# A change to a kernel

A Trainium2 kernel in Tile for eight cores. Each change is traced through the code before it is run; then its result is given, and at the end why.

## The inputs

From the reference program:

~~~python
kernel_name = 'mk_prb_d1_jaxref_r8_455eb1'
~~~

The reference program's inputs, by name, type and shape, before any split over the cores:

~~~text
L0_attn_hidden_states: bfloat16 [1, 1024, 512]
L0_attn_in_proj_w: bfloat16 [18560, 512]
L0_attn_conv_w: bfloat16 [10240, 1, 4]
L0_attn_conv_b: bfloat16 [10240]
L0_attn_dt_bias: bfloat16 [128]
L0_attn_A_log: bfloat16 [128]
L0_attn_D: bfloat16 [128]
L0_attn_norm_w: bfloat16 [8192]
L0_attn_out_proj_w: bfloat16 [512, 8192]
L0_ffn_c1_w: bfloat16 [16, 512]
L0_ffn_c2_w: bfloat16 [1792, 16]
L0_ffn_w1: bfloat16 [1792, 512]
L0_ffn_w2t: bfloat16 [1792, 512]
~~~

## The kernel

This version passes the check below.

~~~python
import concourse.bass as bass
import concourse.tile as tile
from concourse import mybir
from concourse.kernels.custom_comms.mesh import (
    tile_mesh_allgather_device,
    tile_mesh_reducescatter_device,
)
ALL8 = ("core_a", "core_b", "hbm")
BF = mybir.dt.bfloat16
F32 = mybir.dt.float32
ACT = mybir.ActivationFunctionType
ALU = mybir.AluOpType
AX = mybir.AxisListType
P = 128
HID = 512
T = 1024
NC_ = T // P
KK = HID // P
H = 16
HD = 64
DIN = 8192
GRP = 1024
INT = 224
PIECES = (2, 2, 2, 2)
LOOK = 2
GLOOK = 2
def input_shard_spec():
    return {
        "L0_attn_dt_bias": (ALL8,),
        "L0_attn_A_log": (ALL8,),
        "L0_attn_D": (ALL8,),
        "L0_attn_norm_w": (ALL8,),
        "L0_attn_out_proj_w": (None, ALL8),
        "L0_ffn_c2_w": (ALL8, None),
        "L0_ffn_w1": (ALL8, None),
        "L0_ffn_w2t": (ALL8, None),
    }
def kernel(tc, ins, outs):
    nc = tc.nc
    x_d = ins["L0_attn_hidden_states"]
    w_d = ins["L0_attn_in_proj_w"]
    cw_d = ins["L0_attn_conv_w"]
    cb_d = ins["L0_attn_conv_b"]
    out = outs[0]
    pid = nc.sync.partition_id()
    with (
        tc.sbuf_pool(name="const", bufs=1) as cst,
        tc.sbuf_pool(name="raw", bufs=1) as rawp,
        tc.sbuf_pool(name="work", bufs=2) as wk,
        tc.psum_pool(name="ps", bufs=2) as ps,
    ):
        def psA(shape, name, dt=F32):
            return ps.tile(shape, dt, name=name, tag="A", bufs=3)
        def psY(shape, name):
            return ps.tile(shape, F32, name=name, tag="Y", bufs=3)
        def psT(shape, name, dt=BF):
            return ps.tile(shape, dt, name=name, tag="T", bufs=2)
        def r2(shape, name):
            return rawp.tile(shape, BF, name=name, tag="r2", bufs=8)
        ET = mybir.EngineType
        with tc.manual_schedule(engines={ET.SP, ET.Activation}):
            nc.scalar.preload_act_table_set("natural_log_exp_and_others")
            xin = []
            def load_x(g, eng):
                t_ = wk.tile([P, 2, HID], BF, name="xin", tag="xin", bufs=4)
                eng.dma_start(out=t_[:], in_=x_d[0, g * 2 * P:(g + 1) * 2 * P, :].rearrange("(c p) k -> p c k", p=P))
                xin.append(t_)
            load_x(0, nc.scalar)
            load_x(1, nc.scalar)
            wdc = rawp.tile([32, HID], BF, name="wdc")
            wb = r2([P, 2, HID], "wb")
            wxT = cst.tile([P, KK, GRP], BF, name="wxT")
            for k in range(KK):
                nc.sync.dma_start_transpose(out=wxT[:, k, :], in_=w_d[bass.ds(pid * GRP + DIN, GRP), k * P:(k + 1) * P])
            load_x(2, nc.sync)
            load_x(3, nc.sync)
            for i in range(2):
                nc.sync.dma_start(out=wb[:, i, :], in_=w_d[bass.ds(pid * P + (2 * DIN + 1024 * i), P), :])
            nc.sync.dma_start(out=wdc[0:16, :], in_=w_d[bass.ds(pid * H + (2 * DIN + 2048), H), :])
            nc.sync.dma_start(out=wdc[16:32, :], in_=ins["L0_ffn_c1_w"][:, :])
            cwx = cst.tile([P, 8, 4], BF, name="cwx")
            cwb = cst.tile([P, 2, 4], BF, name="cwb")
            cbb = cst.tile([P, 2], BF, name="cbb")
            cbx = cst.tile([P, 8], BF, name="cbx")
            wgT = cst.tile([P, KK, GRP], BF, name="wgT")
            wbT = cst.tile([P, KK, 2, P], BF, name="wbT")
            nc.sync.dma_start(
                out=cwx[:],
                in_=cw_d[bass.ds(pid * GRP, GRP), 0, :].rearrange("(p q) k -> p q k", q=8),
            )
            nc.sync.dma_start(out=cbx[:], in_=cb_d[bass.ds(pid * GRP, GRP)].rearrange("(p q) -> p q", q=8))
            for i in range(2):
                nc.sync.dma_start(out=cwb[:, i, :], in_=cw_d[bass.ds(pid * P + (DIN + 1024 * i), P), 0, :])
                nc.sync.dma_start(out=cbb[:, i:i + 1], in_=cb_d[bass.ds(pid * P + (DIN + 1024 * i), P)].unsqueeze(1))
            for i in range(2):
                nc.sync.dma_start_transpose(out=wbT[:, :, i, :], in_=wb[:, i, :])
            c2 = rawp.tile([112, 2, 2, 16], BF, name="c2")
            for i in range(2):
                nc.sync.dma_start(out=c2[:, :, i, :], in_=ins["L0_ffn_c2_w"].rearrange("(q p) k -> p q k", q=2))
        w1T = cst.tile([P, KK, INT], BF, name="w1T")
        w2 = cst.tile([112, 2, HID], BF, name="w2")
        wo = [r2([P, GRP], "wo") for _ in range(4)]
        xres = cst.tile([P, NC_, HID // 8], BF, name="xres")
        nw = cst.tile([P, 8], BF, name="nw")
        def late_loads():
            for k in range(KK):
                nc.sync.dma_start_transpose(out=wgT[:, k, :], in_=w_d[bass.ds(pid * GRP, GRP), k * P:(k + 1) * P])
            for k in range(KK):
                nc.sync.dma_start_transpose(out=w1T[:, k, :], in_=ins["L0_ffn_w1"][:, k * P:(k + 1) * P])
            nc.sync.dma_start(out=w2[:], in_=ins["L0_ffn_w2t"].rearrange("(q p) k -> p q k", q=2))
            for mb in range(4):
                nc.sync.dma_start(out=wo[mb][:], in_=ins["L0_attn_out_proj_w"][mb * P:(mb + 1) * P, :])
            nc.sync.dma_start(out=xres[:], in_=x_d[0, :, bass.ds(pid * (HID // 8), HID // 8)].rearrange("(c p) k -> p c k", p=P))
            nc.sync.dma_start(out=nw[:], in_=ins["L0_attn_norm_w"].rearrange("(p q) -> p q", q=8))
        with tc.manual_schedule(engines={ET.Pool, ET.DVE}):
            onesf = cst.tile([P, P], F32, name="onesf")
            nc.vector.memset(onesf[:], 1.0)
            onesb = cst.tile([P, P], BF, name="onesb")
            nc.vector.memset(onesb[:], 1.0)
            def tri(name, cmp, base, pat, mult, src, dt_):
                f = cst.tile([P, P], dt_, name=name)
                nc.gpsimd.affine_select(out=f[:], in_=src[:], compare_op=cmp, fill=0.0,
                                        base=base, pattern=[[pat, P]], channel_multiplier=mult)
                return f
            ident = tri("identb", ALU.is_equal, 0, -1, 1, onesb, BF)
            alog = cst.tile([P, H], BF, name="alog")
            dtb = cst.tile([P, H], BF, name="dtb")
            dD = cst.tile([P, H], BF, name="dD")
            for t_, nm in ((dtb, "L0_attn_dt_bias"), (alog, "L0_attn_A_log"), (dD, "L0_attn_D")):
                nc.gpsimd.dma_start(out=t_[:], in_=ins[nm][:].unsqueeze(0).broadcast_to([P, H]))
            le_f = tri("lef", ALU.is_ge, 0, 1, -1, onesf, F32)
            le_b = tri("leb", ALU.is_ge, 0, 1, -1, onesb, BF)
            gt_f = tri("gtf", ALU.is_gt, 0, -1, 1, onesf, F32)
            gt_b = tri("gtb", ALU.is_gt, 0, -1, 1, onesb, BF)
            mhalf = cst.tile([P, 2], F32, name="mhalf")
            nc.gpsimd.memset(mhalf[:, 0:1], -0.5)
            nc.gpsimd.memset(mhalf[:, 1:2], 0.5)
            eps = cst.tile([P, 1], F32, name="eps")
            nc.vector.memset(eps[:], 1e-5)
            leE = cst.tile([P, P, H], BF, name="leE")
            nc.gpsimd.tensor_copy(out=leE[:], in_=le_b[:].unsqueeze(2).broadcast_to([P, P, H]))
        def cp(eng, out, in_):
            if eng is nc.scalar:
                nc.scalar.copy(out=out, in_=in_)
            else:
                eng.tensor_copy(out=out, in_=in_)
        def transpose_group(srcs, dst, width=P, eng=None, rows=P, psum=None):
            n = len(srcs)
            pt = (psum or psT)([P, n, width], "ptr", BF)
            for i, s in enumerate(srcs):
                nc.tensor.transpose(pt[0:rows, i, :], s, ident[0:s.shape[0], 0:s.shape[0]])
            cp(eng or nc.vector, dst, pt[0:rows])
        xnT = cst.tile([P, NC_, KK, P], BF, name="xnT")
        mvs = cst.tile([P, 2, 4, 2], F32, name="mvs")
        rss = cst.tile([P, 2, 4], F32, name="rss")
        nmean = cst.tile([P, 3], F32, name="nmean")
        def ln_stats(c):
            st = wk.tile([P, 6], F32, name="st")
            nc.vector.bn_stats(out=st[:], in_=xin[c // 2][:, c % 2, :])
            nc.vector.bn_aggr(out=mvs[:, c // 4, c % 4, :], in_=st[:])
        def ln_stats_act(c):
            x_ = xin[c // 2][:, c % 2, :]
            junk = wk.tile([P, GRP], BF, name="sq", bufs=1)
            nc.scalar.activation(out=junk[:, 0:HID], in_=x_, func=ACT.Copy, accum_out=nmean[:, 0:1])
            nc.scalar.activation(out=nmean[:, 1:2], in_=nmean[:, 0:1], func=ACT.Copy, scale=-1.0 / HID)
            nc.scalar.activation(out=junk[:, HID:GRP], in_=x_, func=ACT.Square, bias=nmean[:, 1:2],
                                 accum_out=nmean[:, 2:3])
            r = rss[:, c // 4, c % 4:c % 4 + 1]
            nc.scalar.activation(out=r, in_=nmean[:, 2:3], func=ACT.Ln, scale=1.0 / HID, bias=eps[:])
            nc.scalar.activation(out=r, in_=r, func=ACT.Exp, scale=-0.5)
        def ln_rstd(c, n=2):
            r = rss[:, c // 4, c % 4:c % 4 + n]
            nc.scalar.activation(out=r, in_=mvs[:, c // 4, c % 4:c % 4 + n, 1], func=ACT.Ln, bias=eps[:])
            nc.scalar.activation(out=r, in_=r, func=ACT.Exp, scale=-0.5)
        def ln_apply(c, mean=None):
            xn = xin[c // 2][:, c % 2, :]
            nc.vector.tensor_scalar(out=xn, in0=xn, scalar1=mvs[:, c // 4, c % 4, 0:1] if mean is None else mean,
                                    scalar2=rss[:, c // 4, c % 4:c % 4 + 1],
                                    op0=ALU.subtract if mean is None else ALU.add, op1=ALU.mult)
        def ln_trans(c, eng=nc.scalar, psum=None):
            xn = xin[c // 2][:, c % 2, :]
            transpose_group([xn[:, k * P:(k + 1) * P] for k in range(KK)],
                            xnT[:, c], eng=eng, psum=psum)
        def ln_trans_dma(g):
            nc.sync.dma_start_transpose(out=xnT[:, 2 * g:2 * g + 2].rearrange("p c k t -> p (c k) t"),
                                        in_=xin[g][:].rearrange("p c k -> p (c k)"))
        wdcT = cst.tile([P, KK, 32], BF, name="wdcT")
        PAD = 3
        bpre = cst.tile([P, 2, PAD + T], BF, name="bpre")
        nc.vector.memset(bpre[:, :, 0:PAD], 0.0)
        xpre = cst.tile([P, 2, 8 * (PAD + 512)], BF, name="xpre")
        def xp(q, th, a=0, b=PAD + 512):
            return xpre[:, th, q * (PAD + 512) + a:q * (PAD + 512) + b]
        nc.vector.memset(xpre[:, 0, :].rearrange("p (q t) -> p q t", q=8)[:, :, 0:PAD], 0.0)
        cwxf = cst.tile([P, 8, 4], F32, name="cwxf")
        cwbf = cst.tile([P, 2, 4], F32, name="cwbf")
        cbxf = cst.tile([P, 8], F32, name="cbxf")
        dgb = cst.tile([P, 2, 4, P], BF, name="dgb")
        BCT = cst.tile([P, 2, T], BF, name="BCT")
        Btok = cst.tile([P, NC_, P], BF, name="Btok")
        nc.vector.memset(dgb[:, 0], 0.0)
        def warm(n):
            wt = psY([P, 512], "warm")
            for _ in range(n):
                nc.tensor.matmul(wt[:], onesb[:], dgb[:, 0].rearrange("p k f -> p (k f)"), start=True, stop=True)
        def proj1(dst, lhs, th, eng):
            pp = psA([P, 512], "pp")
            for k in range(KK):
                nc.tensor.matmul(pp[:].rearrange("p (c t) -> p c t", c=4), lhs(k), xnT[:, th * 4:(th + 1) * 4, k, :],
                                 start=(k == 0), stop=(k == KK - 1))
            cp(eng, dst, pp[:])
        def proj_bc(i, th, eng):
            t0 = th * 512
            proj1(bpre[:, i, PAD + t0:PAD + t0 + 512], lambda k: wbT[:, k, i, :], th, eng)
        def proj_x(q, th, eng):
            proj1(xp(q, th, PAD), lambda k: wxT[:, k, :].rearrange("p (c q) -> p q c", q=8)[:, q, :], th, eng)
        z = cst.tile([P, NC_, H], F32, name="z")
        za = cst.tile([P, NC_, H], F32, name="za")
        dt = cst.tile([P, NC_, H], F32, name="dt")
        Ab = cst.tile([P, H], F32, name="Ab")
        a = cst.tile([P, NC_, H], F32, name="a")
        abf = cst.tile([P, NC_, H], BF, name="abf")
        edec = cst.tile([P, 3, NC_, H], F32, name="edec")
        uhl = cst.tile([P, NC_, 2, 16], BF, name="uhl")
        dtx = cst.tile([P, NC_, H, 8], BF, name="dtx")
        ex = cst.tile([P, NC_, H, 8], BF, name="ex")
        wx_ = cst.tile([P, NC_, H, 8], BF, name="wx_")
        sx = cst.tile([P, NC_, H, 8], BF, name="sx")
        dDx = cst.tile([P, H, 8], BF, name="dDx")
        zps = []
        def dt_proj():
            zp = psA([P, NC_, 32], "zp")
            zps.append(zp)
            for c in range(NC_):
                for k in range(KK):
                    nc.tensor.matmul(zp[:, c, :], xnT[:, c, k, :], wdcT[:, k, :],
                                     start=(k == 0), stop=(k == KK - 1))
        def dt_chain1():
            zp = zps[0]
            nc.vector.tensor_tensor(out=z[:], in0=zp[:, :, 0:16], in1=dtb[:].unsqueeze(1).broadcast_to([P, NC_, H]),
                                    op=ALU.add)
            nc.vector.scalar_tensor_tensor(out=za[:], in0=z[:], scalar=-1.0, in1=z[:], op0=ALU.mult, op1=ALU.min)
            nc.scalar.activation(out=Ab[:], in_=alog[:], func=ACT.Exp)
            nc.scalar.activation(out=za[:], in_=za[:], func=ACT.Exp)
            nc.scalar.activation(out=za[:], in_=za[:], func=ACT.Ln, bias=1.0)
            nc.vector.tensor_copy(out=uhl[:, :, 0, :], in_=zp[:, :, 16:32])
            nc.vector.tensor_tensor(out=uhl[:, :, 1, :], in0=zp[:, :, 16:32], in1=uhl[:, :, 0, :], op=ALU.subtract)
        def dt_chain2():
            nc.vector.scalar_tensor_tensor(out=dt[:], in0=z[:], scalar=0.0, in1=za[:], op0=ALU.max, op1=ALU.add)
            nc.vector.scalar_tensor_tensor(out=a[:], in0=dt[:], scalar=-1.0,
                                           in1=Ab[:].unsqueeze(1).broadcast_to([P, NC_, H]),
                                           op0=ALU.mult, op1=ALU.mult)
            nc.vector.tensor_copy(out=abf[:], in_=a[:])
        def decays():
            cums = psA([P, 3, NC_ * H], "cums")
            af = a[:].rearrange("p c h -> p (c h)")
            nc.tensor.matmul(cums[:, 0, :], le_f[:], af, start=True, stop=True)
            nc.tensor.matmul(cums[:, 1, :], gt_f[:], af, start=True, stop=True)
            nc.tensor.matmul(cums[:, 2, :], onesf[:], af, start=True, stop=True)
            nc.scalar.activation(out=edec[:].rearrange("p s c h -> p s (c h)"), in_=cums[:], func=ACT.Exp)
        def expand_dve():
            nc.vector.tensor_tensor(out=edec[:, 1], in0=edec[:, 1], in1=dt[:], op=ALU.mult)
        def expand():
            for t_, src in ((dtx, dt[:]), (ex, edec[:, 0]), (wx_, edec[:, 1]), (sx, edec[:, 2])):
                nc.gpsimd.tensor_copy(out=t_[:], in_=src.unsqueeze(3).broadcast_to([P, NC_, H, 8]))
            nc.gpsimd.tensor_copy(out=dDx[:], in_=dD[:].unsqueeze(2).broadcast_to([P, H, 8]))
        L = cst.tile([P, NC_, H, P], BF, name="L")
        Rs = {}
        def makeR(c, eng=nc.vector, n=1):
            R = wk.tile([P, P, H], BF, name="R", tag="r4", bufs=3)
            w = P // n
            for i in range(n):
                eng.tensor_tensor(out=R[:, i * w:(i + 1) * w], in0=leE[:, i * w:(i + 1) * w],
                                  in1=abf[:, c, :].unsqueeze(1).broadcast_to([P, w, H]), op=ALU.mult)
            Rs[c] = R
        def makeL(c, b):
            df = psY([P, 32, H], "df")
            nc.tensor.matmul(df[:].rearrange("p i h -> p (i h)"), gt_b[:],
                             Rs[c][:, b * 32:(b + 1) * 32, :].rearrange("p i h -> p (i h)"), start=True, stop=True)
            nc.scalar.activation(out=L[:, c, :, b * 32:(b + 1) * 32].rearrange("p h i -> p i h"),
                                 in_=df[:], func=ACT.Exp)
        def conv_consts(i):
            for t_, src in (((cwxf, cwx), (cbxf, cbx)), ((cwbf, cwb),))[i]:
                nc.vector.tensor_copy(out=t_[:], in_=src[:])
        def conv_diag_bc():
            for i in range(2):
                nc.gpsimd.tensor_tensor(out=dgb[:, i], in0=ident[:].unsqueeze(1).broadcast_to([P, 4, P]),
                                        in1=cwbf[:, i, :].unsqueeze(2).broadcast_to([P, 4, P]), op=ALU.mult)
        bcs = {}
        def conv_bc_pe(th, psum, parts=range(2)):
            t0 = th * 512
            for i in parts:
                pp = psum([P, 512], "pp")
                for k in range(4):
                    nc.tensor.matmul(pp[:], dgb[:, i, k, :], bpre[:, i, t0 + k:t0 + k + 512],
                                     start=(k == 0), stop=(k == 3))
                bcs[th, i] = pp
        def conv_bc_act(th):
            t0 = th * 512
            for i in range(2):
                nc.scalar.activation(out=BCT[:, i, t0:t0 + 512], in_=bcs[th, i][:], func=ACT.Silu, bias=cbb[:, i:i + 1])
        def b_trans(th):
            nc.sync.dma_start_transpose(out=Btok[:, th * 4:(th + 1) * 4, :], in_=BCT[:, 0, th * 512:(th + 1) * 512])
        def conv_x(q, th, eng=nc.vector):
            if th == 0:
                nc.gpsimd.tensor_copy(out=xp(q, 1, 0, PAD), in_=xp(q, 0, 512))
            if th == 0:
                ta, tb = (wk.tile([P, 2, 512], BF, name=n_) for n_ in ("y", "t1"))
            else:
                ta, tb = (wk.tile([P, 2, 512], BF, name=n_, tag="xin", bufs=4) for n_ in ("ta", "tb"))
            for k in range(4):
                one = dict(scalar2=cbxf[:, q:q + 1], op1=ALU.add) if k == 0 else dict(scalar2=None)
                eng.tensor_scalar(out=(ta if k < 2 else tb)[:, k % 2, :], in0=xp(q, th, k, k + 512),
                                  scalar1=cwxf[:, q, k:k + 1], op0=ALU.mult, **one)
            (nc.gpsimd if th == 0 and q in (4, 5) else eng).tensor_tensor(out=ta[:], in0=ta[:], in1=tb[:], op=ALU.add)
            nc.gpsimd.tensor_tensor(out=xp(q, th, PAD), in0=ta[:, 0, :], in1=ta[:, 1, :], op=ALU.add)
        xtall = cst.tile([P, NC_, 8, P], BF, name="xtall")
        xts = [xtall[:, c].rearrange("p q (h d) -> p q h d", h=H) for c in range(NC_)]
        xcs = [wxT[:].rearrange("p c (q d) -> p c q d", q=8),
               xpre[:, 0, 0:4 * GRP].rearrange("p (c q d) -> p c q d", c=4, q=8)]
        dgx = {}
        NQ = 4
        def silu_x(q, th, src):
            nc.scalar.activation(out=xcs[th][:, :, q, :], in_=src, func=ACT.Silu, bias=cbx[:, q:q + 1])
        def conv_silu(c, th, nq=8):
            src = xpre[:, th, :].rearrange("p (q t) -> p q t", q=8)[:, 0:nq, PAD + c * P:PAD + (c + 1) * P]
            nc.scalar.activation(out=xcs[th][:, c, 0:nq, :], in_=src, func=ACT.Silu)
        def conv_diag(q):
            if q % 2 == 0:
                dgx[q // 2] = wk.tile([P, 2, 4, P], BF, name="dgx", tag="xin", bufs=4)
            nc.gpsimd.tensor_tensor(out=dgx[q // 2][:, q % 2], in0=ident[:].unsqueeze(1).broadcast_to([P, 4, P]),
                                    in1=cwxf[:, q, :].unsqueeze(2).broadcast_to([P, 4, P]), op=ALU.mult)
        def conv_pe(q, th):
            pp = psA([P, 4, P], "pp")
            for k in range(4):
                nc.tensor.matmul(pp[:].rearrange("p c d -> p (c d)"), dgx[q // 2][:, q % 2, k, :],
                                 xp(q, th, k, k + 512), start=(k == 0), stop=(k == 3))
            silu_x(q, th, pp[:])
        def x_trans(th, cs=range(4)):
            for c in cs:
                nc.sync.dma_start_transpose(out=xtall[:, th * 4 + c], in_=xcs[th][:, c].rearrange("p q d -> p (q d)"))
        uT = cst.tile([P, 2, P], BF, name="uT")
        c2T = cst.tile([P, 2, 112], BF, name="c2T")
        c2r = rawp.tile([112, 2, 4, 32], BF, name="c2r")
        woT = cst.tile([P, 8, HID], BF, name="woT")
        nwf = cst.tile([P, 8], F32, name="nwf")
        def ffn_weights():
            nc.sync.dma_start_transpose(out=uT[:], in_=uhl[:].rearrange("p c i k -> p (c i k)"))
            transpose_group([c2r[:, q].rearrange("p r k -> p (r k)") for q in range(2)], c2T[:], width=112)
        def c2_repeat():
            for q in range(2):
                nc.gpsimd.tensor_copy(out=c2r[:, q], in_=c2[:, q].rearrange("p i k -> p (i k)").unsqueeze(1)
                                      .broadcast_to([112, 4, 32]))
        def out_weights(qs):
            if 0 in qs:
                nc.vector.tensor_copy(out=nwf[:], in_=nw[:])
            for q in qs:
                pt = psT([P, 4, P], "ptr")
                for mb in range(4):
                    nc.tensor.transpose(pt[:, mb, :], wo[mb][:].rearrange("p (c q) -> p q c", q=8)[:, q, :], ident[:])
                nc.vector.tensor_scalar(out=woT[:, q, :], in0=pt[:].rearrange("p a b -> p (a b)"),
                                        scalar1=nwf[:, q:q + 1], scalar2=None, op0=ALU.mult)
        def bch(t_, n=8):
            return t_.unsqueeze(1).broadcast_to([P, n, H, 8])
        Ds = {c: {} for c in range(NC_)}
        piece_of = [(p, j, n) for p, n in enumerate(PIECES) for j in range(n)]
        state = {"part": None}
        def rms(c):
            D = Ds[c]
            ms = wk.tile([P, 1], F32, name="ms")
            rr = wk.tile([P, 2], F32, name="rr")
            nc.gpsimd.tensor_scalar(out=ms[:], in0=D["ssq"][:], scalar1=1.0 / GRP, scalar2=1e-5,
                                    op0=ALU.mult, op1=ALU.add)
            nc.gpsimd.tensor_tensor(out=rr[:], in0=ms[:].broadcast_to([P, 2]), in1=mhalf[:], op=ALU.pow)
            D["rr"] = rr
        def state_decay(c):
            if 0 < c < NC_ - 1:
                Sd = wk.tile([P, 8, H, 8], BF, name="Sd", bufs=1)
                nc.gpsimd.tensor_tensor(out=Sd[:], in0=Ds[c]["S"][:], in1=bch(sx[:, c]), op=ALU.mult)
                Ds[c]["Sd"] = Sd
        def cross(c):
            if c == 0:
                return
            t1 = wk.tile([P, 8, H, 8], BF, name="t1")
            for hf in range(2):
                cs = psY([P, 4, H, 8], "cs")
                qs = slice(hf * 4, (hf + 1) * 4)
                nc.tensor.matmul(cs[:].rearrange("p q h d -> p (q h d)"), BCT[:, 1, c * P:(c + 1) * P],
                                 Ds[c]["S"][:, qs].rearrange("p q h d -> p (q h d)"),
                                 start=True, stop=True)
                nc.vector.tensor_tensor(out=t1[:, qs], in0=cs[:], in1=bch(ex[:, c], 4), op=ALU.mult)
                if hf == 0 and c < NC_ - 2:
                    ytrans_pe(c - 1)
            Ds[c]["u"] = t1
        def cross_add(c):
            if c > 0:
                t1 = Ds[c]["u"]
                nc.vector.tensor_tensor(out=t1[:], in0=t1[:], in1=Ds[c]["Dx"], op=ALU.add)
        def ffn_scale(c):
            D = Ds[c]
            hs = wk.tile([P, INT], BF, name="hs")
            nc.vector.tensor_scalar(out=hs[:], in0=D["hm"][:], scalar1=D["rr"][:, 1:2], scalar2=None, op0=ALU.mult)
            D["hs"] = hs
        def new_state(c):
            if c == NC_ - 1:
                return
            D = Ds[c]
            Snew = wk.tile([P, 8, H, 8], BF, name="Sst")
            for hf in range(2):
                dS = psY([P, 512], "dS")
                qs = slice(hf * 4, (hf + 1) * 4)
                nc.tensor.matmul(dS[:], Btok[:, c, :], D["xw"][:, qs].rearrange("p q h d -> p (q h d)"),
                                 start=True, stop=True)
                nc.scalar.copy(out=Snew[:, qs].rearrange("p q h d -> p (q h d)"), in_=dS[:])
            Ds[c + 1]["S"] = Snew
        def state_add(c):
            if 0 < c < NC_ - 1:
                Snew = Ds[c + 1]["S"]
                nc.vector.tensor_tensor(out=Snew[:], in0=Snew[:], in1=Ds[c]["Sd"][:], op=ALU.add)
        def ydiag(c, hf):
            D = Ds[c]
            if hf == 0:
                D["y"] = wk.tile([P, 8, H, 8], BF, name="y")
            y = D["y"]
            Yd = psY([P, 8, 8, 8], "Yd")
            for h in range(8):
                nc.tensor.matmul(Yd[:, h], L[:, c, hf * 8 + h, :], D["xs"][:, :, hf * 8 + h, :],
                                 start=True, stop=True)
            hs = slice(hf * 8, (hf + 1) * 8)
            nc.scalar.copy(out=y[:, :, hs, :].rearrange("p q h d -> p h q d"), in_=Yd[:])
        def ygate(c):
            D = Ds[c]
            y = D["y"]
            nc.vector.tensor_tensor(out=y[:], in0=y[:], in1=(D["u"][:] if c > 0 else D["Dx"]), op=ALU.add)
            nc.vector.tensor_tensor(out=y[:], in0=y[:], in1=D["sg"][:], op=ALU.mult)
        def ysquare(c):
            D = Ds[c]
            sq = wk.tile([P, GRP], BF, name="sq", bufs=1)
            D["ssq"] = wk.tile([P, 1], F32, name="ssq")
            nc.scalar.activation(out=sq[:], in_=D["y"][:].rearrange("p q h d -> p (q h d)"), func=ACT.Square,
                                 accum_out=D["ssq"][:])
        def ytrans_pe(c):
            D = Ds[c]
            yf = D["y"][:].rearrange("p q h d -> p (q h d)")
            pt = psT([P, 8, P], "ptr")
            for q in range(8):
                nc.tensor.transpose(pt[:, q, :], yf[:, q * P:(q + 1) * P], ident[:])
            D["yTp"] = pt
        def ytrans_act(c):
            D = Ds[c]
            D["yT"] = wk.tile([P, 8, P], BF, name="yT")
            nc.scalar.copy(out=D["yT"][:], in_=D["yTp"][:])
        def ytrans(c):
            ytrans_pe(c)
            ytrans_act(c)
        def htrans(c):
            D = Ds[c]
            D["hT"] = wk.tile([112, 2, P], BF, name="hT")
            transpose_group([D["hs"][:, q * 112:(q + 1) * 112] for q in range(2)], D["hT"][:], rows=112, eng=nc.scalar)
        def outproj(c, steps=range(10)):
            D = Ds[c]
            for q in steps:
                if q == 0:
                    D["p1"] = psA([P, HID], "p1")
                if q < 8:
                    nc.tensor.matmul(D["p1"][:], D["yT"][:, q, :], woT[:, q, :], start=(q == 0),
                                     stop=(q == 7 and c >= NC_ - 2))
                else:
                    nc.tensor.matmul(D["p1"][:], D["hT"][:, q - 8, :], w2[:, q - 8, :], start=False, stop=(q == 9))
        def ffn_trans(c, eng):
            D = Ds[c]
            D["hT"] = wk.tile([112, 2, P], BF, name="hT")
            transpose_group([D["hm"][:, q * 112:(q + 1) * 112] for q in range(2)], D["hT"][:], rows=112, eng=eng)
        def ffn_out(c, evac=True):
            D = Ds[c]
            p2 = psA([P, HID], "p2")
            for q in range(2):
                nc.tensor.matmul(p2[:], D["hT"][:, q, :], w2[:, q, :], start=(q == 0), stop=(q == 1))
            D["p2"] = p2
            if evac:
                ffn_evac(c)
        def ffn_evac(c):
            D = Ds[c]
            D["F"] = wk.tile([P, HID], F32, name="F", tag="xin", bufs=4)
            nc.scalar.copy(out=D["F"][:], in_=D["p2"][:])
        def part_sum(c):
            D = Ds.pop(c)
            pc, j, n = piece_of[c]
            if j == 0:
                state["part"] = wk.tile([P, n, HID], BF, name="part")
            part = state["part"]
            nc.vector.scalar_tensor_tensor(out=part[:, j, :], in0=D["p1"][:], scalar=D["rr"][:, 0:1], in1=D["F"][:],
                                           op0=ALU.mult, op1=ALU.add)
            return (c - j, n, part) if j == n - 1 else None
        def ytrans2(c):
            D = Ds[c]
            yf = D["y"][:].rearrange("p q h d -> p (q h d)")
            D["yT"] = wk.tile([P, 8, P], BF, name="yT")
            for i, e in ((0, nc.scalar), (1, nc.vector)):
                transpose_group([yf[:, q * P:(q + 1) * P] for q in range(4 * i, 4 * i + 4)],
                                D["yT"][:, 4 * i:4 * i + 4, :], eng=e)
        def part_out(c):
            D = Ds.pop(c)
            p1 = D["p1"]
            pc, j, n = piece_of[c]
            if j == 0:
                state["part"] = wk.tile([P, n, HID], BF, name="part")
            part = state["part"]
            nc.scalar.activation(out=part[:, j, :], in_=p1[:], func=ACT.Copy, scale=D["rr"][:, 0:1])
            return (c - j, n, part) if j == n - 1 else None
        def xscale(c):
            D = Ds[c]
            xt = xts[c]
            D["xs"] = r2([P, 8, H, 8], "xs")
            nc.vector.tensor_tensor(out=D["xs"][:], in0=xt, in1=bch(dtx[:, c]), op=ALU.mult)
            if c < NC_ - 1:
                D["xw"] = r2([P, 8, H, 8], "xw")
                (nc.vector if c == 0 else nc.gpsimd).tensor_tensor(out=D["xw"][:], in0=xt, in1=bch(wx_[:, c]),
                                                                   op=ALU.mult)
        def dscale(c):
            Ds[c]["Dx"] = xts[c]
            nc.gpsimd.tensor_tensor(out=xts[c], in0=xts[c], in1=bch(dDx[:]), op=ALU.mult)
        def gmat_pe(c):
            tsl = slice(c * P, (c + 1) * P)
            gm = psT([P, P], "gm", F32)
            nc.tensor.matmul(gm[:], BCT[:, 0, tsl], BCT[:, 1, tsl], start=True, stop=True)
            Ds[c]["gm"] = gm
        def gmat_dve(c):
            Gm = wk.tile([P, P], BF, name="Gm")
            nc.vector.tensor_tensor(out=Gm[:], in0=Ds[c]["gm"][:], in1=le_b[:], op=ALU.mult)
            nc.vector.tensor_tensor(out=L[:, c], in0=L[:, c],
                                    in1=Gm[:].unsqueeze(1).broadcast_to([P, H, P]), op=ALU.mult)
        def gmat(c):
            gmat_pe(c)
            gmat_dve(c)
        def gate(c, hf):
            D = Ds[c]
            if hf == 0:
                D["sg"] = r2([P, 8, H, 8], "sg")
            gp = psA([P, 8, 8, 8], "gp")
            for k in range(KK):
                nc.tensor.matmul(gp[:].rearrange("p h d q -> p (h d q)"), xnT[:, c, k, :],
                                 wgT[:, k, hf * 512:(hf + 1) * 512], start=(k == 0), stop=(k == KK - 1))
            nc.scalar.activation(out=D["sg"][:, :, hf * 8:(hf + 1) * 8, :].rearrange("p q h d -> p h d q"),
                                 in_=gp[:], func=ACT.Silu)
        def ffn(c):
            ffn_pe(c)
            ffn_dve(c)
        def ffn_pe(c):
            fp = psA([P, 2, INT], "fp")
            for k in range(KK):
                nc.tensor.matmul(fp[:, 0, :], xnT[:, c, k, :], w1T[:, k, :],
                                 start=(k == 0), stop=(k == KK - 1))
            r = slice(c % 4 * 32, c % 4 * 32 + 32)
            nc.tensor.matmul(fp[:, 1, :], uT[r, c // 4, :], c2T[r].rearrange("p q c -> p (q c)"),
                             start=True, stop=True)
            Ds[c]["fp"] = fp
        def ffn_dve(c):
            fp = Ds[c]["fp"]
            mx = wk.tile([P, 7], F32, name="mx")
            iv = fp[:, 1, :].rearrange("p (b s) -> p b s", s=32)
            nc.vector.tensor_reduce(out=mx[:], in_=iv, axis=AX.X, op=ALU.max)
            mk = wk.tile([P, 7, 32], BF, name="mk")
            nc.vector.tensor_tensor(out=mk[:], in0=iv, in1=mx[:].unsqueeze(2).broadcast_to([P, 7, 32]), op=ALU.is_ge)
            hm = wk.tile([P, INT], BF, name="hm", bufs=3)
            nc.vector.scalar_tensor_tensor(out=hm[:], in0=fp[:, 0, :], scalar=0.0,
                                           in1=mk[:].rearrange("p b s -> p (b s)"), op0=ALU.max, op1=ALU.mult)
            Ds[c]["hm"] = hm
        GROUPS = [list(range(8))]
        def reduce_piece(c0, n, part):
            mine = wk.tile([P, n, HID // 8], BF, name="mine")
            every = wk.tile([P, n, 8, HID // 8], BF, name="every")
            block = tc.collective(replica_groups=GROUPS, shared_outs=[mine[:], every[:]], shared_ins=[part[:]], sems=1)
            cc = block.__enter__()
            inc = cc.remote_dma_broadcast_einops(
                mine[:], part[:], remote_sem=cc.sems[0], reduce="R p c (S f) -> S p c f", op=ALU.add, sizes={"S": 8})
            return c0, n, part, mine, every, block, cc, inc
        def gather_piece(c0, n, part, mine, every, block, cc, inc):
            nc.gpsimd.tensor_tensor(out=mine[:], in0=mine[:], in1=xres[:, c0:c0 + n], op=ALU.add)
            inc += cc.remote_dma_broadcast_einops(
                every[:], mine[:], remote_sem=cc.sems[0], repeat="R p c f -> S p c R f", sizes={"S": 8})
            cc.wait_inc(cc.sems[0], inc, acquire=[every[:]], acquire_for_writing=[part[:]])
            block.__exit__(None, None, None)
            return c0, n, every[:]
        def store_piece(c0, n, every):
            nc.sync.dma_start(
                out=out[0, c0 * P:(c0 + n) * P, :].rearrange("(c p) m -> p c m", p=P),
                in_=every.rearrange("p c r f -> p c (r f)"))
        TAIL = ((NC_ - 4, 2), (NC_ - 2, 1), (NC_ - 1, 1))
        F8 = HID // 8
        def open_last():
            E = {}
            every = [wk.tile([P, 2, 8, F8], BF, name="every") for _ in range(2)]
            E["every"] = [every[0][:], every[1][:, 0:1], every[1][:, 1:2]]
            box = [wk.tile([P, 2, 9, F8], BF, name="box", tag="r4", bufs=3) for _ in range(2)]
            E["box"] = [box[0][:], box[1][:, 0:1], box[1][:, 1:2]]
            mine = [wk.tile([P, 2, F8], BF, name="mine") for _ in range(2)]
            E["sum"] = [mine[0][:], mine[1][:, 0:1], mine[1][:, 1:2]]
            for j, (c0, n) in enumerate(TAIL):
                nc.gpsimd.tensor_copy(out=E["box"][j][:, :, 8, :], in_=xres[:, c0:c0 + n])
            E["block"] = tc.collective(replica_groups=GROUPS, sems=2 * len(TAIL),
                                       shared_outs=[e[:] for e in every] + [b[:, :, 0:8, :] for b in box])
            E["cc"] = E["block"].__enter__()
            return E
        def send_last(E, j, part):
            cc = E["cc"]
            dst = E["box"][j][:, :, 0:8, :]
            inc = cc.remote_dma_broadcast_einops(dst, part, remote_sem=cc.sems[2 * j],
                                                 rearrange="R p c (S f) -> S p c R f", sizes={"S": 8})
            cc.wait_inc(cc.sems[2 * j], inc, acquire=[dst])
        def sum_last(E, j):
            with nc.allow_low_precision(reason="the slice is rounded once, to the output's type"):
                nc.vector.tensor_reduce(out=E["sum"][j], in_=E["box"][j].rearrange("p c r f -> p c f r"),
                                        axis=AX.X, op=ALU.add)
        def spread_last(E, j):
            cc = E["cc"]
            inc = cc.remote_dma_broadcast_einops(E["every"][j], E["sum"][j], remote_sem=cc.sems[2 * j + 1],
                                                 repeat="R p c f -> S p c R f", sizes={"S": 8})
            cc.wait_inc(cc.sems[2 * j + 1], inc, acquire=[E["every"][j]])
        def close_last(E):
            E["block"].__exit__(None, None, None)
        V, A = nc.vector, nc.scalar
        man = tc.manual_schedule(engines={ET.Pool, ET.PE, ET.Activation, ET.DVE, ET.SP})
        with man:
            warm(15)
            for c in range(2):
                ln_stats(c)
            ln_stats_act(3)
            ln_rstd(0)
            ln_stats(2)
            ln_rstd(2, 1)
            ln_apply(0)
            ln_trans(0)
            ln_apply(1)
            ln_trans(1)
            ln_apply(3, nmean[:, 1:2])
            ln_apply(2)
            ln_trans(3, V, psA)
            ln_trans(2, V, psA)
            proj_x(0, 0, A)
            for c in range(4, 6):
                ln_stats(c)
            ln_rstd(4, 2)
            proj_x(1, 0, A)
            for c in range(6, 8):
                ln_stats(c)
            ln_rstd(6, 2)
            proj_x(2, 0, A)
            ln_apply(4)
            ln_apply(5)
            ln_trans_dma(2)
            conv_consts(0)
            proj_x(3, 0, A)
            ln_apply(6)
            ln_apply(7)
            ln_trans_dma(3)
            late_loads()
            proj_x(4, 0, A)
            transpose_group([wdc[:, k * P:(k + 1) * P] for k in range(KK)], wdcT[:], width=32, eng=A)
            conv_x(0, 0)
            proj_bc(0, 0, A)
            proj_bc(1, 0, A)
            proj_x(5, 0, A)
            conv_x(1, 0)
            conv_x(2, 0)
            c2_repeat()
            proj_x(6, 0, A)
            dt_proj()
            dt_chain1()
            proj_x(7, 0, A)
            dt_chain2()
            makeR(0, n=4)
            rest = [lambda i=i: proj_bc(i, 1, A) for i in range(2)]
            rest += [lambda q=q: proj_x(q, 1, V if q in (1, 3, 5) else A) for q in range(8)]
            rest.pop(0)()
            rest.pop(0)()
            makeR(1)
            conv_consts(1)
            makeR(2)
            for c in range(NC_):
                for b in range(4):
                    makeL(c, b)
                    if c > 0 and rest and (b == 1 or b == 3 and c % 2 == 0):
                        rest.pop(0)()
                if c == 0:
                    decays()
                    expand_dve()
                if c + 3 < NC_:
                    makeR(c + 3, nc.gpsimd if c == 0 else V)
                conv_x((c + 3) % 8, (c + 3) // 8)
                if c == 2:
                    conv_diag_bc()
                if c == 4:
                    ffn_weights()
                if c == 5:
                    expand()
                if c >= 6:
                    conv_bc_pe(0, psA if c == 6 else psY, [c - 6])
                if c >= 5:
                    out_weights({5: [0], 6: [1, 2], 7: [3, 4]}[c])
            assert not rest
            conv_silu(0, 0)
            x_trans(0, [0])
            conv_x(3, 1)
            for q in range(NQ, 8):
                conv_diag(q)
            conv_bc_act(0)
            b_trans(0)
            gate(0, 0)
            ffn_pe(0)
            conv_silu(1, 0)
            x_trans(0, [1])
            gate(0, 1)
            ffn_dve(0)
            gmat(0)
            xscale(0)
            dscale(0)
            gate(1, 0)
            conv_silu(2, 0)
            x_trans(0, [2])
            ffn_pe(1)
            gmat(1)
            gate(1, 1)
            xscale(1)
            conv_silu(3, 0)
            x_trans(0, [3])
            ffn_dve(1)
            conv_pe(4, 1)
            red = gat = sto = None
            for c in range(NC_ - 2):
                o = c > 0
                state_decay(c)
                new_state(c)
                if o:
                    ysquare(c - 1)
                    rms(c - 1)
                cross(c)
                cross_add(c)
                state_add(c)
                if c > 1:
                    red = part_out(c - 2)
                if red:
                    gat = reduce_piece(*red)
                    red = None
                ydiag(c, 0)
                if o:
                    ytrans_act(c - 1)
                if c == 0:
                    conv_silu(0, 1, NQ)
                    conv_pe(5, 1)
                    out_weights([5])
                gate(c + GLOOK, 0)
                ydiag(c, 1)
                if c == 0:
                    conv_pe(6, 1)
                    conv_silu(1, 1, NQ)
                    out_weights([6])
                    conv_pe(7, 1)
                    out_weights([7])
                if o:
                    ffn_scale(c - 1)
                ygate(c)
                dscale(c + 1)
                ffn_pe(c + LOOK)
                gate(c + GLOOK, 1)
                if o:
                    htrans(c - 1)
                gmat_pe(c + LOOK)
                if c < NC_ - 3:
                    ffn_dve(c + LOOK)
                    gmat_dve(c + LOOK)
                    xscale(c + LOOK)
                if c == 0:
                    conv_silu(2, 1, NQ)
                    conv_silu(3, 1, NQ)
                    x_trans(1)
                    conv_bc_pe(1, psA)
                    conv_bc_act(1)
                    b_trans(1)
                if sto:
                    store_piece(*sto)
                    sto = None
                if gat:
                    sto = gather_piece(*gat)
                    gat = None
                if 0 < c < NC_ - 3:
                    outproj(c - 1)
            c = NC_ - 2
            ysquare(c - 1)
            state_decay(c)
            cross(c)
            outproj(c - 2, range(4))
            ytrans(c - 1)
            rms(c - 1)
            new_state(c)
            gmat_dve(c + 1)
            xscale(c + 1)
            dscale(c + 1)
            if sto:
                store_piece(*sto)
                sto = None
            ends = open_last()
            outproj(c - 2, range(4, 10))
            ffn_trans(c, A)
            state_add(c)
            ffn_scale(c - 1)
            ydiag(c, 0)
            ydiag(c, 1)
            htrans(c - 1)
            cross_add(c)
            ffn_dve(c + 1)
            cross(c + 1)
            ydiag(c + 1, 0)
            ffn_out(c, False)
            ffn_trans(c + 1, A)
            red = part_out(c - 2)
            assert red is None
            ygate(c)
            outproj(c - 1, range(4))
            ydiag(c + 1, 1)
            ffn_evac(c)
            outproj(c - 1, range(4, 10))
            cross_add(c + 1)
            _, _, part = part_out(c - 1)
            send_last(ends, 0, part[:])
            ygate(c + 1)
            ytrans2(c)
            ffn_out(c + 1, False)
            ysquare(c)
            rms(c)
            outproj(c, range(4))
            ffn_evac(c + 1)
            ytrans2(c + 1)
            outproj(c, range(4, 8))
            ysquare(c + 1)
            part_sum(c)
            part = state["part"]
            send_last(ends, 1, part[:, 0:1])
            rms(c + 1)
            sum_last(ends, 0)
            spread_last(ends, 0)
            outproj(c + 1, range(8))
            store_piece(*TAIL[0], ends["every"][0])
            part_sum(c + 1)
            send_last(ends, 2, part[:, 1:2])
            sum_last(ends, 1)
            spread_last(ends, 1)
            store_piece(*TAIL[1], ends["every"][1])
            sum_last(ends, 2)
            spread_last(ends, 2)
            close_last(ends)
            store_piece(*TAIL[2], ends["every"][2])
~~~

## The check

Each version is built for the chip and then run in the instruction-level simulator with its race detector on. The run must end, and the outputs must be finite and agree with the reference within bounds. A version can fail by a data race, a semaphore race, a deadlock, NaN or inf, wrong values, a read of memory that it has not written, or a refusal by the build. The simulator fills memory that was never written with NaN and refuses most reads of bytes that still belong to an earlier tile. Tile gives a tile its slot at its first write; tiles of one tag take their slots in the order in which the code first writes them, while other ready work may be reordered; a deadlock over slots is found when the kernel is built.

## Change 1, to the kernel above

~~~diff
--- before.py
+++ after.py
@@ -719,7 +719,9 @@
             conv_silu(2, 0)
             x_trans(0, [2])
             ffn_pe(1)
+            out_weights([5, 6])
             gmat(1)
+            out_weights([7])
             gate(1, 1)
             xscale(1)
             conv_silu(3, 0)
@@ -748,15 +750,12 @@
                 if c == 0:
                     conv_silu(0, 1, NQ)
                     conv_pe(5, 1)
-                    out_weights([5])
                 gate(c + GLOOK, 0)
                 ydiag(c, 1)
                 if c == 0:
                     conv_pe(6, 1)
                     conv_silu(1, 1, NQ)
-                    out_weights([6])
                     conv_pe(7, 1)
-                    out_weights([7])
                 if o:
                     ffn_scale(c - 1)
                 ygate(c)
~~~

### Trace

1. Hunk one adds `out_weights([5, 6])` between `ffn_pe(1)` and `gmat(1)`, and `out_weights([7])` between `gmat(1)` and `gate(1, 1)`. It touches psT tag "T" (2 slots), `wo[0..3]` (tag "r2", 8 slots), `nwf`, `ident` and `woT[:, 5..7]`. Hunk two deletes the calls for 5, 6 and 7 from the `c == 0` trip. No shape, semaphore or index changes.

2. Are all columns still produced once? The early calls are `{5: [0], 6: [1, 2], 7: [3, 4]}[c]`, giving 0 to 4. The new calls give 5, 6 and 7. The first reader is `outproj(0)` in trip c=1, through `woT[:, q, :]`. Eight columns, each written once and before that read.

3. Are the inputs written by then? `wo[mb]` is loaded in `late_loads()`, called after `ln_trans_dma(3)`. Its four tiles were already transposed for q=0 at c=5. `nwf` is written under `if 0 in qs`, in that same earlier call. `ident` is older still. No read under a new name occurs.

4. Tag "T" by hand. `gm(0)` is written in `gmat(0)`, which precedes `gate(1, 0)` and `ffn_pe(1)`. The following order becomes pt5, pt6, gm(1), pt7, and then gm(2) in trip 0. With two slots, pt6 may wait for gm(0) to be read by `gmat_dve(0)`, gm(1) for the evacuation of pt5, pt7 for that of pt6, and gm(2) for `gmat_dve(1)`.
   DVE carries the evacuations in the same order: `gmat_dve(0)`, `xscale(0)`, pt5, pt6, `gmat_dve(1)`, pt7, `xscale(1)`. Each PE wait points at DVE work that needs only earlier PE work.

5. Could DVE be held in `xscale(0)`, ahead of the pt5 evacuation, by something behind PE's new wait? It needs `dtx` and `wx_` from `expand()` on Pool, and `xtall[:, 0]` from `x_trans(0, [0])`. That transpose follows `conv_silu(0, 0)`, whose source is the finished first-half convolution. None of these needs gm(1) or later PE work.

6. Tag "r2" by hand. First writes are wb, wo0 to wo3, sg0, xs0, xw0: eight slots. sg1 in `gate(1, 0)` is ninth and can take wb's slot, last read by the `wbT` transposes. xs1 is tenth.
   Before the change wo was still needed in trip 0, so xs1 had to rely on xw0, released by the `new_state(0)` matmuls; xw1 could use xs0 after `ydiag(0, 1)`, and sg2 a wo slot after `out_weights([7])`.
   Afterwards the last wo reads are the pt7 transposes on PE, ahead of `gate(1, 1)`. These wait only for the pt6 evacuation, which is ahead of `xscale(1)` on DVE. Thus xs1, xw1, sg2 and xs2 have the four wo slots. Slot pressure falls, and no cycle appears.

7. Tag "A" has three slots. fp0, the two gp tiles of `gate(0, 1)` and `gate(1, 0)`, fp1 and the gp of `gate(1, 1)` keep their order. Could fp1 hold a slot that the added work needs? The additions use only "T". `gate(1, 1)` may wait for an ACT read of the gp of `gate(1, 0)`, or for `ffn_dve(0)`, which precedes `gmat(0)` on DVE. ACT's `conv_silu(2, 0)` needs no new PE result. This closes.

8. Trip 0 without the three calls: `conv_pe(5, 1)`, `conv_pe(6, 1)` and `conv_pe(7, 1)` use tag "A" and `dgx` in tag "xin". Their evacuation is `silu_x` on ACT, not an `out_weights` line. No wait belonged to the removed calls except their own slot and data dependencies. In trip 0, gm(2) meets tag "T" with pt7 and gm(1), both evacuated earlier on DVE.

9. PSUM rules. A pt tile is [128, 4, 128] bf16, 1 KiB, and gm is 512 B of fp32; each fits its own 2 KiB bank. pt precedes gm(1) in a slot, so could stale accumulation bits matter? The gm matmul has `start=True`, and the Trainium skill's PSUM page says the first-matmul flag clears the bits and overwrites. The transposes write packed bf16 runs of even length, which that page allows. DVE reads PSUM and writes SBUF, legal. Bank sharing between PE and DVE is ordered by tile dependencies, and live tiles hold separate banks.

10. Values: `woT[:, q, :]` still receives the same transpose times `nwf[:, q:q + 1]`; only time changes. Space is unchanged, as no tile is added. The riskiest access is the gm(1) matmul into pt5's slot, closed by the pt5 `tensor_scalar` standing before `gmat_dve(1)` on DVE and depending only on finished PE work. The next is xs1 into a wo slot, closed by the pt7 transposes ahead of `gate(1, 1)`. No fault was found, so the forecast is a pass.

Verdict before the run: it passes the check (chance of passing: 95 in 100).

### Result

The version passed the check.

## Why change 1 passed

A near version deadlocked:

~~~text
concourse.bass_interp.DeadlockException: Deadlock detected!
Tile ptr_880 (needed by I-881, InstMatmult from kernel.py::360) is waiting for a slot of tag 'T' of pool 'ps' (bufs=2); all of that tag's slots are held by ptr_868, ptr_874.
Tile xs_850 (needed by I-851, InstTensorTensor from kernel.py::515) is waiting for a slot of tag 'r2' of pool 'raw' (bufs=8); all of that tag's slots are held by sg_787, sg_824, wo_150, wo_151, wo_152, wo_153, xs_819, xw_821.
If the tiles on a line above must be live at the same time, raise bufs= for their tag or give some of them another tag.
[cut]
~~~

From that version to this one:

~~~diff
--- before.py
+++ after.py
@@ -720,5 +720,7 @@
             x_trans(0, [2])
             ffn_pe(1)
+            out_weights([5, 6])
             gmat(1)
+            out_weights([7])
             gate(1, 1)
             xscale(1)
@@ -727,5 +729,4 @@
             ffn_dve(1)
             conv_pe(4, 1)
-            out_weights([5, 6, 7])
             red = gat = sto = None
             for c in range(NC_ - 2):
~~~

Tag "r2" is the tight place. At `xscale(1)` its eight slots hold `wo` four times, `sg` of chunks 0 and 1, and `xs` and `xw` of chunk 0, so `xs` of chunk 1 needs a release. Here the added `out_weights([5, 6])` and `out_weights([7])` stand before `xscale(1)`. Each `tensor_scalar` that evacuates their PSUM tiles is therefore ahead of it on DVE, and the last transposes that read `wo` can finish on PE.

The near version had `out_weights([5, 6, 7])` after `xscale(1)`. Its message names exactly those eight holders. `xs_850` held DVE, so `ptr_868` and `ptr_874`, likely columns 5 and 6, were never evacuated behind it. `ptr_880`, likely column 7, got neither of the two "T" slots, so the `wo` tiles stayed live. The matmuls of `new_state(0)` and `ydiag(0, 1)`, which would free `xw` and `xs` of chunk 0, stood behind those transposes on PE.

The rule comes from the code and the message: under `manual_schedule` an instruction waiting for a slot must not stand ahead, on its own engine, of the work that leads to that slot's release. The original kernel had the calls after `new_state(0)`, so `xw` of chunk 0 could be released first.

On a chip. No chip run of this version is shown, and a pass in the simulator leaves that open.

The trace in hindsight. The forecast was right. Step 6 decided it: it counts the eight "r2" holders and places the last `wo` reads clear of `xscale(1)`; step 4 supplies the DVE order that keeps the "T" slots moving. The near version's message confirms the eight holders at `xs` of chunk 1. The pass settles, for the build and simulator, the doubts of steps 4, 5 and 7 about a cycle through tags "T" and "A", and the column coverage of step 2. No step rested on left-out lines.

To carry over. When PSUM-evacuating work that also ends the life of SBUF tiles is moved under a manual schedule, list the full tag's holders at the next first write and check that the evacuations and last reads leading to a release do not stand behind that write on their engines.
